# Deeper prefetch in the expert-FFN tile pipeline: `RA` row loads moved three tiles earlier, normalise, transpose and hi/lo split one tile earlier, with more buffer slots and a longer unrolled head

A Trainium2 kernel in raw Bass, reviewed for correctness before it was run.

## The reference

~~~python
import numpy as np
import jax
import jax.numpy as jnp
def _softmax(x, axis=-1):
    return jax.nn.softmax(x, axis=axis)
def _gelu(x):
    return jax.nn.gelu(x, approximate=True)
def _silu(x):
    return jax.nn.silu(x)
def _sigmoid(x):
    return jax.nn.sigmoid(x)
def _layernorm(x, axis=-1, eps=1e-05):
    m = jnp.mean(x, axis=axis, keepdims=True)
    v = jnp.var(x, axis=axis, keepdims=True)
    return (x - m) / jnp.sqrt(v + eps)
def _scatter_add(tgt, idx, src, axis=0):
    return tgt.at[idx].add(src)
def _segment_sum(src, seg, n):
    return jax.ops.segment_sum(src, seg, n)
kernel_name = 'mk_adj_ffn_d1_adj_r2_2a3826'
def setup_inputs(seed: int=0):
    np.random.seed(seed)
    _w = jnp.asarray
    def _rec_inputs():
        import jax
        import jax.numpy as jnp
        _gk = jax.random.key(seed)
        x = -0.0002928 + 1 * jax.random.normal(jax.random.fold_in(_gk, 1), (64, 128, 128), jnp.float32)
        _a = jax.random.bernoulli(jax.random.fold_in(_gk, 2), 0.03125, (64, 128, 128))
        _a = jnp.logical_or(_a, jnp.swapaxes(_a, -1, -2))
        _a = jnp.logical_or(_a, jnp.eye(128, dtype=bool))
        adj = _a.astype(jnp.int32)
        return (x, adj)
    x, adj = _rec_inputs()
    def _L0_gnn_setup():
        import jax, jax.numpy as jnp
        import numpy as np
        key = jax.random.key(seed)
        k1, k2, k3, k4 = jax.random.split(key, 4)
        B, N, F, U = (8, 1024, 128, 128)
        x = jax.random.normal(k1, (B, N, F), dtype=jnp.float32)
        adj = jax.random.randint(k2, (B, N, N), 0, 2, dtype=jnp.int32)
        W_msg = jax.random.normal(k3, (F, U), dtype=jnp.float32) / np.sqrt(F)
        W_upd = jax.random.normal(k4, (F, U), dtype=jnp.float32) / np.sqrt(F)
        bias = jnp.zeros((U,), dtype=jnp.float32)
        return {'x': x, 'adj': adj, 'W_msg': W_msg, 'W_upd': W_upd, 'bias': bias}
    _L0_gnn_all = _L0_gnn_setup()
    _L0_gnn_in = {k: v for k, v in _L0_gnn_all.items() if k in ('W_msg', 'W_upd', 'bias')}
    del _L0_gnn_all
    def _L0_ffn_setup():
        import jax, jax.numpy as jnp
        import numpy as np
        TOP_K = 2
        LN_EPS = 1e-05
        key = jax.random.key(seed)
        ks = jax.random.split(key, 8)
        B, S, D, E, H = (16, 512, 128, 8, 512)
        x = jax.random.normal(ks[0], (B, S, D), dtype=jnp.float32)
        Wr = jax.random.normal(ks[1], (D, E), dtype=jnp.float32) * 0.1
        br = jnp.zeros((E,), dtype=jnp.float32)
        ln_g = jnp.ones((E, D), dtype=jnp.float32)
        ln_b = jnp.zeros((E, D), dtype=jnp.float32)
        W1 = jax.random.normal(ks[2], (E, D, H), dtype=jnp.float32) * (1.0 / np.sqrt(D))
        b1 = jnp.zeros((E, H), dtype=jnp.float32)
        W2 = jax.random.normal(ks[3], (E, H, D), dtype=jnp.float32) * (1.0 / np.sqrt(H))
        b2 = jnp.zeros((E, D), dtype=jnp.float32)
        return {'x': x, 'Wr': Wr, 'br': br, 'ln_g': ln_g, 'ln_b': ln_b, 'W1': W1, 'b1': b1, 'W2': W2, 'b2': b2}
    _L0_ffn_all = _L0_ffn_setup()
    _L0_ffn_in = {k: v for k, v in _L0_ffn_all.items() if k in ('Wr', 'br', 'ln_g', 'ln_b', 'W1', 'b1', 'W2', 'b2')}
    del _L0_ffn_all
    return {'x': x, 'adj': adj, 'L0_gnn_W_msg': _L0_gnn_in['W_msg'], 'L0_gnn_W_upd': _L0_gnn_in['W_upd'], 'L0_gnn_bias': _L0_gnn_in['bias'], 'L0_ffn_Wr': _L0_ffn_in['Wr'], 'L0_ffn_br': _L0_ffn_in['br'], 'L0_ffn_ln_g': _L0_ffn_in['ln_g'], 'L0_ffn_ln_b': _L0_ffn_in['ln_b'], 'L0_ffn_W1': _L0_ffn_in['W1'], 'L0_ffn_b1': _L0_ffn_in['b1'], 'L0_ffn_W2': _L0_ffn_in['W2'], 'L0_ffn_b2': _L0_ffn_in['b2']}
def reference(x, adj, L0_gnn_W_msg, L0_gnn_W_upd, L0_gnn_bias, L0_ffn_Wr, L0_ffn_br, L0_ffn_ln_g, L0_ffn_ln_b, L0_ffn_W1, L0_ffn_b1, L0_ffn_W2, L0_ffn_b2):
    import jax
    import jax.numpy as jnp
    def _L0_gnn_ref(x, adj, W_msg, W_upd, bias):
        import jax, jax.numpy as jnp
        import numpy as np
        a = adj.astype(x.dtype)
        h = jnp.einsum('bnf,fu->bnu', x, W_msg)
        msg_sum = jnp.einsum('bij,biu->bju', a, h)
        deg = jnp.sum(a, axis=1)
        messages = jnp.where(deg[..., None] > 0, msg_sum / jnp.maximum(deg, 1.0)[..., None], 0.0)
        out = jnp.einsum('bnf,fu->bnu', x, W_upd) + messages + bias
        return jax.nn.relu(out)
    def _L0_ffn_ref(x, Wr, br, ln_g, ln_b, W1, b1, W2, b2):
        import jax, jax.numpy as jnp
        import numpy as np
        TOP_K = 2
        LN_EPS = 1e-05
        B, S, D = x.shape
        N = B * S
        xt = x.reshape(N, D)
        logits = xt @ Wr + br
        probs = jax.nn.softmax(logits, axis=-1)
        top_p, top_idx = jax.lax.top_k(probs, TOP_K)
        weights = top_p / top_p.sum(axis=-1, keepdims=True)
        mu = xt.mean(axis=-1, keepdims=True)
        var = ((xt - mu) ** 2).mean(axis=-1, keepdims=True)
        xn = (xt - mu) * jax.lax.rsqrt(var + LN_EPS)
        xe = xn[None, :, :] * ln_g[:, None, :] + ln_b[:, None, :]
        h = jax.nn.gelu(jnp.einsum('end,edh->enh', xe, W1) + b1[:, None, :], approximate=False)
        y = jnp.einsum('enh,ehd->end', h, W2) + b2[:, None, :]
        y_tok = jnp.transpose(y, (1, 0, 2))
        sel = jnp.take_along_axis(y_tok, top_idx[:, :, None], axis=1)
        out = (weights[:, :, None] * sel).sum(axis=1)
        return out.reshape(B, S, D)
    x = x + _L0_gnn_ref(_layernorm(x, axis=-1), adj, L0_gnn_W_msg, L0_gnn_W_upd, L0_gnn_bias)
    x = x + _L0_ffn_ref(_layernorm(x, axis=-1), L0_ffn_Wr, L0_ffn_br, L0_ffn_ln_g, L0_ffn_ln_b, L0_ffn_W1, L0_ffn_b1, L0_ffn_W2, L0_ffn_b2)
    return x
_drawn_inputs = setup_inputs
def setup_inputs(seed=0):
    import zlib
    import numpy as np
    out = dict(_drawn_inputs(seed))
    spreads = {'L0_gnn_bias': (0.0, 0.1),
     'L0_ffn_br': (0.0, 0.1),
     'L0_ffn_ln_g': (1.0, 0.2),
     'L0_ffn_ln_b': (0.0, 0.1),
     'L0_ffn_b1': (0.0, 0.1),
     'L0_ffn_b2': (0.0, 0.1)}
    factors = {}
    for name, (base, spread) in spreads.items():
        noise = np.random.default_rng([zlib.crc32(name.encode()), seed]).standard_normal(out[name].shape)
        drawn = base * np.exp(spread * noise) if base else spread * noise
        out[name] = jnp.asarray(drawn.astype(out[name].dtype))
    for name, factor in factors.items():
        out[name] = (out[name] * factor).astype(out[name].dtype)
    return out
~~~

## The kernel before

This version passed the check below.

Parts that the change does not touch are left out, as marked.

~~~python
import numpy as np
import concourse.bass as bass
from concourse import mybir
from contextlib import ExitStack
F32, F16, BF16, I32 = mybir.dt.float32, mybir.dt.float16, mybir.dt.bfloat16, mybir.dt.int32
ALU = mybir.AluOpType
ACT = mybir.ActivationFunctionType
AX = mybir.AxisListType
P = 128
B, N, D = 64, 128, 128
E, H = 8, 512
C = H // P
TOKENS = B * N
EPS = 1e-5
G = 8
HG = G // 2
STEPS = B // G
PAIRS = [(a, b) for a in range(E) for b in range(a + 1, E)]
NP = len(PAIRS)
SEG = TOKENS + P
PAD_SEG = NP * SEG
TILES = TOKENS // P + NP - 1
MU, RS, WA, WB, TOK, ROW = D, D + 1, D + 2, D + 3, D + 4, D + 8
BIG = -3.0e38
# ... lines 25 to 35 left out
def moe_gnn(nc, x, adj, W_msg, W_upd, bias, Wr, br, ln_g, ln_b, W1, b1, W2, b2, out):
    ctx = ExitStack()
    with ctx:
        def sb(name, shape, dt):
            return ctx.enter_context(nc.sbuf_tensor(name, shape, dt))
        def sem(name):
            return ctx.enter_context(nc.semaphore(name))
        rows = nc.dram_tensor("rows", (PAD_SEG + P, ROW), F32, kind="Internal").ap()
# ... lines 44 to 63 left out
        w2f = sb("w2f", [P, E, C, D], F32)
        w1h = [sb(f"w1h{c}", [P, E, P], F16) for c in range(C)]
        w1l = [sb(f"w1l{c}", [P, E, P], F16) for c in range(C)]
        w2h = [sb(f"w2h{c}", [P, E, D], F16) for c in range(C)]
        w2l = [sb(f"w2l{c}", [P, E, D], F16) for c in range(C)]
        b1c = [sb(f"b1c{c}", [P, E], F32) for c in range(C)]
        small_rows = sb("small_rows", [2 * E + E * C, P], F32)
        small_cols = sb("small_cols", [P, 2 * E + E * C], F32)
        b2row = sb("b2row", [2, E, D], F32)
        b2sc = sb("b2sc", [2, E, D], F32)
        b2hi = sb("b2hi", [2, E, D], F16)
        b2t = sb("b2t", [P, E, D], F16)
        b2hi32 = sb("b2hi32", [2, E, D], F32)
        halfsel = sb("halfsel", [2, 1], F32)
        ones2 = sb("ones2", [P, P], F16)
        b1s = sb("b1s", [P, C, E], F32)
        gsc = sb("gsc", [P, E], F32)
# ... lines 81 to 84 left out
        X = sb("X", [P, 2, G, D], F32)
        ADJ = sb("ADJ", [P, 2, G, N], I32)
        AF = sb("AF", [P, G, N], F32)
        XN = sb("XN", [P, G, D], F32)
        XNT = sb("XNT", [P, 2, HG * P], F32)
        AGT = sb("AGT", [P, 2, HG * P], F32)
        U = sb("U", [P, 2, HG, D], F32)
        T = sb("T", [P, 2, HG, D], F32)
        SR = sb("SR", [P, 2, G, ROW], F32)
        XT = sb("XT", [P, G, D], F32)
        XTT = sb("XTT", [P, 2, HG * P], F32)
# ... lines 96 to 104 left out
        L = sb("L", [P, 4, G, E], F32)
        rt = sb("rt", [P, 20, G], F32)
        oh = sb("oh", [P, G, NP], BF16)
        pre = sb("pre", [P, G + 1, NP], BF16)
        rk = sb("rk", [P, G, NP], F32)
        pos = sb("pos", [P, 2, G], I32)
        cntf = sb("cntf", [P, NP], F32)
        cnti = sb("cnti", [P, NP], I32)
        ntf = sb("ntf", [P, NP], F32)
        inc = sb("inc", [P, 2, NP], F32)
        tw = sb("tw", [P, 4, NP], F32)
        fld = sb("fld", [P, 4], F32)
        experts = sb("experts", [1, P, 4], I32)
        tile_row = sb("tile_row", [1, P], I32)
        fill = sb("fill", [1, NP], I32)
        RA = sb("RA", [P, 4, ROW], F32)
        RC = sb("RC", [P, 4, ROW], F32)
        xs = sb("xs", [P, 2, D], F32)
        xh = sb("xh", [P, 2, P], F16)
        xl = sb("xl", [P, 2, P], F16)
        gl = sb("gl", [P, 4, H], F32)
        hh = sb("hh", [P, 4, H], F16)
        hl = sb("hl", [P, 4, H], F16)
        o = sb("o", [P, 4, D], F32)
        o1 = sb("o1", [P, 2, D], F32)
        bank = [ctx.enter_context(nc.psum_tensor(f"bank{i}", [P, 512], F32)) for i in range(8)]
        consts = sem("consts")
        gnn_w = sem("gnn_w")
        ffn_w = sem("ffn_w")
        x_in = [sem(f"x_in{i}") for i in range(2)]
        adj_in = [sem(f"adj_in{i}") for i in range(2)]
        dve = sem("dve_done")
        setup_pe = sem("setup_pe")
        amax_in = sem("amax_in")
        amax_out = sem("amax_out")
# ... lines 140 to 152 left out
        weights_ready = sem("weights_ready")
        ra_in = [sem(f"ra_in{i}") for i in range(4)]
        rc_in = [sem(f"rc_in{i}") for i in range(4)]
        xs_ready, xtb_done, xh_ready, xl_ready = sem("xs_ready"), sem("xtb_done"), sem("xh_ready"), sem("xl_ready")
        z_done, g_ready, h_ready, y_done = sem("z_done"), sem("g_ready"), sem("h_ready"), sem("y_done")
        o_ready = sem("o_ready")
        passed = sem("passed")
        stored = [sem(f"stored{i}") for i in range(4)]
        block = ctx.enter_context(nc.Block())
        N_GNN_W = 5 + HG
        N_FFN_W = 6
        def wait_alone(eng, semaphore, value):
            eng.wait_ge(semaphore, value)
            eng.sem_inc(passed, 1)
        def live(j, lag, n):
            return not isinstance(j, int) or 0 <= j - lag < n
        def late(j, k):
            return not isinstance(j, int) or j - k >= 0
        def stage_a(step):
            for j in range(STEPS + 2):
                step(j, j // 2, j % 2)
        B_FIRST = 4
        B_TURNS = (TILES - 3 - B_FIRST) // 4
        B_LAST = B_FIRST + 4 * B_TURNS
        def stage_b(eng, step, last, rebase=None):
            for t in range(B_FIRST):
                step(t, t // 4, t % 4)
            with eng.Fori(1, 1 + B_TURNS) as i:
                if rebase:
                    rebase(i)
                for k in range(4):
                    step(4 * i + k, i, k)
            if rebase:
                rebase(1 + B_TURNS)
            for t in range(B_LAST, last):
                step(t, t // 4, t % 4)
        def load_experts(eng, t, n):
            return nc.values_load_multi_w_load_instructions(
                experts[0:1, bass.ds(t, 1), 0:n].rearrange("o t f -> o (t f)"), engines=[eng.engine], min_val=0,
                max_val=E - 1, skip_runtime_bounds_check_because="an expert's index times 0 or 1")[1]
        @block.sync
        def _(sp):
            def load(j, jh, par):
                if not live(j, 0, STEPS):
                    return
                if late(j, 2):
                    wait_alone(sp, x2_ready, 2 * (j - 1))
                    wait_alone(sp, adj_f32, j - 1)
                sp.dma_start(X[:, par], x[bass.ds(j * G, G)].rearrange("g n f -> n g f"))\
                    .then_inc(x_in[par], 16)
                sp.dma_start(ADJ[:, par], adj[bass.ds(j * G, G)].rearrange("g n f -> n g f"))\
                    .then_inc(adj_in[par], 16)
            for j in range(STEPS):
                load(j, j // 2, j % 2)
            sp.wait_ge(consts, N_CONSTS)
            sp.dma_start(rows[PAD_SEG:PAD_SEG + P, :], padrow[:, :]).then_inc(padded, 16)
            sp.wait_ge(fill_ready, 1)
            with sp.Fori(0, NP) as i:
                at = sp.value_load(fill[0:1, bass.ds(i, 1)], min_val=0, max_val=PAD_SEG - P)
                sp.dma_start(rows[bass.ds(at, P), :], padrow[:, :]).then_inc(padded, 16)
            for par in range(2):
                sp.wait_ge(scattered[par], 16 * G * STEPS // 2)
            sp.wait_ge(padded, 16 * (NP + 1))
            sp.wait_ge(tab_ready, 6)
            def tile_loads(t, th, q):
                if live(t, 0, TILES):
                    at = sp.value_load(tile_row[0:1, bass.ds(t, 1)], min_val=0, max_val=PAD_SEG)
                    if late(t, 4):
                        wait_alone(sp, xs_ready, t - 3)
                    sp.dma_start(RA[:, q], rows[bass.ds(at, P), :]).then_inc(ra_in[q], 16)
                    if late(t, 4):
                        wait_alone(sp, o_ready, t - 3)
                        wait_alone(sp, stored[q], 16 * th)
                    sp.dma_start(RC[:, q], rows[bass.ds(at, P), :]).then_inc(rc_in[q], 16)
            stage_b(sp, tile_loads, TILES)
            for q in range(4):
                sp.wait_ge(stored[q], 16 * len(range(q, TILES, 4)))
        @block.gpsimd
        def _(pool):
            n = [0]
            def const(instruction):
                instruction.then_inc(consts, 1)
                n[0] += 1
            def settle():
                pool.wait_ge(consts, n[0])
            const(pool.memset(ident[:], 0.0))
            const(pool.memset(ones_f[:], 1.0))
            const(pool.memset(ones_row[:], 1.0))
            const(pool.memset(tri[:], 1.0))
            const(pool.memset(ones_b[:], 1.0))
# ... lines 243 to 254 left out
            const(pool.iota(rev[:], pattern=[[0, G], [-1, E]], base=E, channel_multiplier=0,
                            allow_small_or_imprecise_dtypes=True))
            off = 0
            for a in range(E - 1):
                k = E - 1 - a
                const(pool.iota(keys[:, :, off:off + k], pattern=[[0, G], [-1, k]],
                                base=E * (E - a) + E - (a + 1), channel_multiplier=0,
                                allow_small_or_imprecise_dtypes=True))
                const(pool.iota(exp_a[:, off:off + k], pattern=[[0, k]], base=a, channel_multiplier=0,
                                allow_small_or_imprecise_dtypes=True))
                const(pool.iota(exp_b[:, off:off + k], pattern=[[1, k]], base=a + 1, channel_multiplier=0,
                                allow_small_or_imprecise_dtypes=True))
                off += k
            const(pool.iota(rowb[:], pattern=[[0, G], [SEG, NP]], base=0, channel_multiplier=0,
                            allow_small_or_imprecise_dtypes=True))
            const(pool.iota(tcol[:], pattern=[[0, 1]], base=0, channel_multiplier=1,
                            allow_small_or_imprecise_dtypes=True))
            const(pool.iota(halfsel[:], pattern=[[0, 1]], base=0, channel_multiplier=1,
                            allow_small_or_imprecise_dtypes=True))
            const(pool.iota(tok[:], pattern=[[P, G]], base=0, channel_multiplier=1,
                            allow_small_or_imprecise_dtypes=True))
            const(pool.iota(padrow[:, TOK:TOK + 1].bitcast(I32), pattern=[[0, 1]], base=TOKENS,
                            channel_multiplier=0))
# ... lines 278 to 281 left out
            def step(j, jh, par):
                if live(j, 0, STEPS):
                    pool.wait_ge(ve1_ready, j + 1)
                    if late(j, 1):
                        pool.wait_ge(xn_ready, G * j)
                    pool.tensor_tensor(r1[:], ve1[:], nhalf[:, 0:G], ALU.pow).then_inc(r1_ready, 1)
                if live(j, 1, STEPS):
                    pool.wait_ge(ve2_ready, j)
                    if late(j, 2):
                        pool.wait_ge(xt_ready, (G + 1) * (j - 1))
                    pool.tensor_tensor(r2[:].rearrange("p a g -> p (a g)"), ve2[:].rearrange("p a g -> p (a g)"),
                                       nhalf[:], ALU.pow).then_inc(r2_ready, 1)
                if live(j, 2, STEPS):
                    wait_alone(pool, pos_ready, j - 1)
                    for g in range(G):
                        pool.indirect_dma_start(rows[:, :], bass.IndirectOffsetOnAxis(ap=pos[:, par, g:g + 1], axis=0),
                                                SR[:, par, g, :], None).then_inc(scattered[par], 16)
                    pool.wait_ge(scattered[par], 16 * G * jh)
                    pool.sem_inc(rows_free, 1)
            stage_a(step)
            def store(t, th, q):
                if live(t, 0, TILES):
                    wait_alone(pool, o_ready, t + 1)
                    pool.indirect_dma_start(
                        out[:, :], bass.IndirectOffsetOnAxis(ap=RC[:, q, TOK:TOK + 1].bitcast(I32), axis=0),
                        o[:, q, :], None, bounds_check=TOKENS - 1, oob_is_err=False).then_inc(stored[q], 16)
            stage_b(pool, store, TILES)
        @block.scalar
        def _(act):
# ... lines 311 to 324 left out
            def step(j, jh, par):
# ... lines 326 to 328 left out
                if live(j, 0, STEPS):
                    act.wait_ge(adj_in[par], 16 * (jh + 1))
                    if late(j, 1):
                        act.wait_ge(ta_done, 2 * j)
                    nc.scalar.activation(AF[:], ADJ[:, par], ACT.Copy).then_inc(adj_f32, 1)
                    for h in range(2):
                        act.wait_ge(ta_done, 2 * j + h + 1)
                        if late(j, 1):
                            act.wait_ge(s2_done, 2 * (j - 1) + h + 1)
                        nc.scalar.activation(XNT[:, h], bank[0][:], ACT.Copy).then_inc(xnt_ready, 1)
                        nc.scalar.activation(AGT[:, h], bank[1][:], ACT.Copy).then_inc(xnt_ready, 1)
                    for h in range(2):
                        act.wait_ge(s2_done, 2 * j + h + 1)
                        if late(j, 1):
                            act.wait_ge(msg_used, HG * (2 * (j - 1) + h + 1))
                        nc.scalar.activation(U[:, h].rearrange("p g d -> p (g d)"), bank[2][:], ACT.Copy)\
                            .then_inc(u_ready, 1)
                if live(j, 1, STEPS):
                    for h in range(2):
                        act.wait_ge(xt_done, 2 * (j - 1) + h + 1)
                        if late(j, 2):
                            act.wait_ge(lg_done, 2 * (j - 2) + h + 1)
                        nc.scalar.activation(XTT[:, h], bank[0][:], ACT.Copy).then_inc(xtt_ready, 1)
            stage_a(step)
            def tile(t, th, q):
                def high(t, q):
                    act.wait_ge(xtb_done, t + 1)
                    nc.scalar.activation(xh[:, q % 2], bank[6 + q % 2][:, 0:P], ACT.Copy).then_inc(xh_ready, 1)
                def gelu(t, q, k, ex):
                    u = 2 * t + k
                    z = 2 * (q % 2) + k
                    wait_alone(act, z_done, u + 1)
                    for c in range(C):
                        nc.scalar.activation(gl[:, z, c * P:(c + 1) * P], bank[z][:, c * P:(c + 1) * P], ACT.Gelu,
                                             bias=b1c[c][:, bass.ds(ex, 1)], scale=sc[:, 2:3])\
                            .then_inc(g_ready, 1)
                if isinstance(t, int) and t == 0:
                    act.wait_ge(weights_ready, 1)
                    act.wait_ge(tab_ready, 6)
                    high(t, q)
                if live(t, 0, TILES):
                    ex = load_experts(act, t, 2)
                    for c in range(C):
                        for k in range(2):
                            act.lower_ap(b1c[c][:, bass.ds(ex[k], 1)])
                    gelu(t, q, 0, ex[0])
                if live(t, -1, TILES):
                    high(t + 1, (q + 1) % 4)
                if live(t, 0, TILES):
                    gelu(t, q, 1, ex[1])
            stage_b(act, tile, TILES)
        @block.tensor
        def _(pe):
            mm = nc.tensor.matmul
            pe.wait_ge(consts, N_CONSTS)
            pe.wait_ge(ffn_w, 16 * N_FFN_W)
            ns = 2 * E + E * C
            nc.tensor.transpose(bank[7][:, 0:ns], small_rows[:, :], ident[0:ns, 0:ns]).then_inc(setup_pe, 1)
            pe.wait_ge(dve, 1)
            for e in range(E):
                for c in range(C):
                    mm(bank[6][:, c * E + e:c * E + e + 1], w1f[:, e, c * P:(c + 1) * P], small_cols[:, E + e:E + e + 1],
                       start=True, stop=True).then_inc(setup_pe, 1)
            pe.wait_ge(gnn_w, 16 * N_GNN_W)
            def step(j, jh, par):
                if live(j, 2, STEPS):
                    pe.wait_ge(oh_ready, j - 1)
                    if late(j, 3):
                        pe.wait_ge(pos_ready, j - 2)
                    mm(bank[7][:, 0:G * NP], tri[:], oh[:].rearrange("p g n -> p (g n)"), start=True, stop=False)
                    mm(bank[7][:, 0:G * NP], ones_b[:], pre[:, 0:G].rearrange("p g n -> p (g n)"), start=False,
                       stop=True).then_inc(rank_done, 1)
                if live(j, 0, STEPS):
                    for h in range(2):
                        pe.wait_ge(xn_ready, G * j + HG * (h + 1))
                        if h == 0:
                            pe.wait_ge(adj_f32, j + 1)
                            if late(j, 1):
                                pe.wait_ge(deg_used, j)
                            if late(j, 2):
                                pe.wait_ge(xtt_ready, 2 * (j - 1))
                        if h == 1 or late(j, 1):
                            pe.wait_ge(xnt_ready, 2 * (2 * j + h))
                        for g in range(HG):
                            gg = h * HG + g
                            nc.tensor.transpose(bank[0][:, g * P:(g + 1) * P], XN[:, gg, :], ident[:])
                            mm(bank[1][:, g * P:(g + 1) * P], XN[:, gg, :], AF[:, gg, :], start=True, stop=True)
                            last = mm(bank[5][:, gg:gg + 1], AF[:, gg, :], ones_f[:], start=True, stop=True)
                        last.then_inc(ta_done, 1)
                    for h in range(2):
                        pe.wait_ge(xnt_ready, 2 * (2 * j + h + 1))
                        if h == 1 or late(j, 1):
                            pe.wait_ge(u_ready, 2 * j + h)
                        if late(j, 1):
                            pe.wait_ge(msg_used, HG * (2 * (j - 1) + h + 1))
                        mm(bank[2][:], ones_row[:], bias_row[:].rearrange("o g d -> o (g d)"), start=True, stop=False)
                        for g in range(HG):
                            mm(bank[2][:, g * P:(g + 1) * P], XNT[:, h, g * P:(g + 1) * P], wupd[:], start=False,
                               stop=(g == HG - 1))
                        for g in range(HG):
                            last = mm(bank[3 + h][:, g * P:(g + 1) * P], AGT[:, h, g * P:(g + 1) * P], wmsg[:],
                                      start=True, stop=True)
                        last.then_inc(s2_done, 1)
                if live(j, 1, STEPS):
                    for h in range(2):
                        pe.wait_ge(xt_ready, (G + 1) * (j - 1) + HG * (h + 1))
                        if h == 0:
                            if live(j, 0, STEPS):
                                pe.wait_ge(xnt_ready, 2 * (2 * j + 2))
                            elif late(j, 2):
                                pe.wait_ge(xtt_ready, 2 * (j - 1))
                        else:
                            pe.wait_ge(xtt_ready, 2 * (j - 1) + 1)
                        for g in range(HG):
                            last = nc.tensor.transpose(bank[0][:, g * P:(g + 1) * P], XT[:, h * HG + g, :], ident[:])
                        last.then_inc(xt_done, 1)
                    for h in range(2):
                        pe.wait_ge(xtt_ready, 2 * (j - 1) + h + 1)
                        if late(j, 2):
                            pe.wait_ge(lg_used, j - 1)
                        for g in range(HG):
                            gg = h * HG + g
                            last = mm(bank[6][:, gg * E:(gg + 1) * E], XTT[:, h, g * P:(g + 1) * P], wr[:],
                                      start=True, stop=True)
                        last.then_inc(lg_done, 1)
            stage_a(step)
            pe.wait_ge(pos_ready, STEPS)
            mm(bank[7][:, 0:NP], ones_b[:], pre[:, 0], start=True, stop=True).then_inc(total_done, 1)
            pe.wait_ge(fld_ready, 1)
            for f in range(3):
                mm(bank[5][0:1, f * P:(f + 1) * P], fld[:, f:f + 1], ident[:], start=True, stop=True)\
                    .then_inc(fld_row, 1)
            pe.wait_ge(weights_ready, 1)
            pe.wait_ge(tab_ready, 6)
            def turn(t, q):
                pe.wait_ge(xs_ready, t + 1)
                nc.tensor.transpose(bank[6 + q % 2][:, 0:P], xs[:, q % 2, :], ident[:]).then_inc(xtb_done, 1)
            def up(t, q, k, ex):
                z = 2 * (q % 2) + k
                if k == 0:
                    pe.wait_ge(xl_ready, t + 1)
                for c in range(C):
                    zz = bank[z][:, c * P:(c + 1) * P]
                    wh = w1h[c][:, bass.ds(ex, 1), :]
                    mm(zz, wh, xh[:, q % 2], start=True, stop=False)
                    mm(zz, wh, xl[:, q % 2], start=False, stop=False)
                    last = mm(zz, w1l[c][:, bass.ds(ex, 1), :], xh[:, q % 2], start=False, stop=True)
                last.then_inc(z_done, 1)
            def down(t, q, k, ex):
                u, z = 2 * t + k, 2 * (q % 2) + k
                pe.wait_ge(h_ready, 2 * (u + 1))
                y = bank[4 + q % 2][:, k * D:(k + 1) * D]
                mm(y, ones2[:], b2t[:, bass.ds(ex, 1), :], start=True, stop=False)
                for c in range(C):
                    mm(y, hh[:, z, c * P:(c + 1) * P], w2h[c][:, bass.ds(ex, 1), :], start=False, stop=False)
                    mm(y, hh[:, z, c * P:(c + 1) * P], w2l[c][:, bass.ds(ex, 1), :], start=False, stop=False)
                    last = mm(y, hl[:, z, c * P:(c + 1) * P], w2h[c][:, bass.ds(ex, 1), :], start=False,
                              stop=(c == C - 1))
                last.then_inc(y_done, 1)
            def addresses_up(ex):
                for c in range(C):
                    for w in (w1h, w1l):
                        pe.lower_ap(w[c][:, bass.ds(ex, 1), :], for_matmul_weights=True)
            def addresses_down(ex):
                pe.lower_ap(b2t[:, bass.ds(ex, 1), :])
                for c in range(C):
                    for w in (w2h, w2l):
                        pe.lower_ap(w[c][:, bass.ds(ex, 1), :])
            def tile(t, th, q):
                if isinstance(t, int) and t == 0:
                    turn(t, q)
                ex = load_experts(pe, t, 4)
                if live(t, 0, TILES):
                    addresses_up(ex[0])
                    up(t, q, 0, ex[0])
                if live(t, -1, TILES):
                    turn(t + 1, (q + 1) % 4)
                if live(t, 1, TILES):
                    addresses_down(ex[2])
                    down(t - 1, (q + 3) % 4, 0, ex[2])
                if live(t, 0, TILES):
                    addresses_up(ex[1])
                    up(t, q, 1, ex[1])
                if live(t, 1, TILES):
                    addresses_down(ex[3])
                    down(t - 1, (q + 3) % 4, 1, ex[3])
            stage_b(pe, tile, TILES + 1)
        @block.vector
        def _(v):
            ts, tt, stt = nc.vector.tensor_scalar, nc.vector.tensor_tensor, nc.vector.scalar_tensor_tensor
            done = Done(v, dve)
            v.wait_ge(consts, N_CONSTS)
# ... lines 521 to 523 left out
            v.wait_ge(gnn_w, 16 * N_GNN_W)
            m = done(nc.vector.tensor_reduce(amw[:], w1f[:], AX.X, ALU.max, apply_absolute_value=True))
            done(nc.vector.tensor_reduce(amax[:, 1:2], w2f[:].rearrange("p e c d -> p (e c d)"), AX.X, ALU.max,
                                         apply_absolute_value=True))
            done(nc.vector.tensor_reduce(amax[0:2, 3:4], b2row[:].rearrange("p e d -> p (e d)"), AX.X, ALU.max,
                                         apply_absolute_value=True))
            v.wait_ge(setup_pe, 1 + E * C)
            m = done(tt(b1s[:], bank[6][:, 0:E * C].rearrange("p (c e) -> p c e", c=C),
                        small_cols[:, 2 * E:].rearrange("p (e c) -> p c e", c=C), ALU.add))
            done.wait(m)
            for c in range(C):
                done(nc.vector.tensor_copy(b1c[c][:], b1s[:, c]))
            done(nc.vector.tensor_reduce(amax[:, 2:3], b1s[:].rearrange("p c e -> p (c e)"), AX.X, ALU.max, apply_absolute_value=True))
            m = done(tt(amw[:], amw[:], small_cols[:, 0:E], ALU.mult))
            done.wait(m)
            nc.vector.tensor_reduce(amax[:, 0:1], amw[:], AX.X, ALU.max, apply_absolute_value=True)\
                .then_inc(amax_in, 1)
            v.wait_ge(amax_out, 1)
# ... lines 542 to 574 left out
            for c in range(C):
                done(tt(w1l[c][:], w1f[:, :, c * P:(c + 1) * P], w1h[c][:], ALU.subtract))
                done(stt(w2l[c][:], w2f[:, :, c], sc[:, 4:5], w2h[c][:], ALU.mult, ALU.subtract))
            m = done(tt(b2hi32[:], b2sc[:], b2hi[:], ALU.subtract))
            done.wait(m)
            m = done(tt(b2hi32[:], b2hi32[:], b2hi[:], ALU.subtract))
            done.wait(m)
            stt(b2t[0:2].rearrange("p e d -> p (e d)"), b2hi32[:].rearrange("p e d -> p (e d)"), halfsel[:, 0:1],
                b2hi[:].rearrange("p e d -> p (e d)"), ALU.mult, ALU.add).then_inc(weights_ready, 1)
            l, q1, o1_, q2 = (L[:, i] for i in range(4))
            m1, k1, m2, k2, hi, key, gap, ex, den, w1_, w2_, sw, dw, sdw, lo = (rt[:, i] for i in range(15))
            shape = [P, G, E]
            def wide(a):
                return a.unsqueeze(2).to_broadcast(shape)
            def step(j, jh, par):
                if live(j, 2, STEPS):
# ... lines 591 to 607 left out
                    done.wait(m)
                    tt(gap, m2, m1, ALU.subtract).then_inc(gap_ready, 1)
                    m = done(tt(q1, q2, wide(m2), ALU.is_equal))
                    done.wait(m)
# ... lines 612 to 683 left out
                if live(j, 1, STEPS):
# ... lines 685 to 688 left out
                    for g in range(G):
                        ts(XT[:, g], SR[:, p1, g, 0:D], mv2[:, g, 0:1], r2[:, 0, g:g + 1], ALU.subtract, ALU.mult)\
                            .then_inc(xt_ready, 1)
                    nc.vector.tensor_copy(SR[:, p1, :, RS], r2[:, 1]).then_inc(xt_ready, 1)
                if live(j, 2, STEPS):
# ... lines 694 to 701 left out
                    done.wait(m)
                    m = done(tt(dw, w2_, w1_, ALU.subtract))
                    done.wait(m)
                    m = done(tt(sdw, sw, dw, ALU.mult))
                    done.wait(m)
                    done(tt(SR[:, par, :, WA], w1_, sdw, ALU.add))
                    done(tt(SR[:, par, :, WB], w2_, sdw, ALU.subtract))
                    done(nc.vector.tensor_copy(SR[:, par, :, TOK].bitcast(I32), tok[:]))
                    v.wait_ge(rank_done, j - 1)
# ... lines 711 to 733 left out
            while s < NP:
# ... lines 735 to 737 left out
                a, s = 1 - a, 2 * s
            last = inc[:, a]
            m = done(tt(tw[:, 0], last, ntf[:], ALU.subtract))
            done.wait(m)
            done(ts(tw[:, 1], tw[:, 0], tcol[:, 0:1], None, ALU.is_le))
            m = done(ts(tw[:, 2], last, tcol[:, 0:1], None, ALU.is_gt))
            done.wait(m)
            m = done(tt(tw[:, 1], tw[:, 1], tw[:, 2], ALU.mult))
            m = done(ts(tw[:, 3], tw[:, 0], tcol[:, 0:1], -float(P), ALU.subtract, ALU.mult))
            done.wait(m)
            m = done(tt(tw[:, 3], tw[:, 3], rowb[:, 0], ALU.add))
            done.wait(m)
            m = done(ts(tw[:, 3], tw[:, 3], float(PAD_SEG), None, ALU.subtract))
            done.wait(m)
            m = done(tt(tw[:, 3], tw[:, 3], tw[:, 1], ALU.mult))
# ... lines 753 to 758 left out
            done.wait(m)
            ts(fld[:, 2:3], fld[:, 2:3], float(PAD_SEG), None, ALU.add).then_inc(fld_ready, 1)
            v.wait_ge(fld_row, 3)
            for k in range(2):
                nc.vector.tensor_copy(experts[:, :, k], bank[5][0:1, k * P:(k + 1) * P]).then_inc(tab_ready, 1)
                nc.vector.tensor_copy(experts[:, 1:, 2 + k], bank[5][0:1, k * P:(k + 1) * P - 1])\
                    .then_inc(tab_ready, 1)
            nc.vector.memset(experts[:, 0, 2:4], 0).then_inc(tab_ready, 1)
            nc.vector.tensor_copy(tile_row[:], bank[5][0:1, 2 * P:3 * P]).then_inc(tab_ready, 1)
            def normal(t, th, q):
                v.wait_ge(ra_in[q], 16 * (th + 1))
                ts(xs[:, q % 2], RA[:, q, 0:D], RA[:, q, MU:MU + 1], RA[:, q, RS:RS + 1], ALU.subtract, ALU.mult)\
                    .then_inc(xs_ready, 1)
            def low(t, q):
                v.wait_ge(xh_ready, t + 1)
                tt(xl[:, q % 2], bank[6 + q % 2][:, 0:P], xh[:, q % 2], ALU.subtract).then_inc(xl_ready, 1)
            def high_half(t, q, k):
                u, z = 2 * t + k, 2 * (q % 2) + k
                v.wait_ge(g_ready, C * (u + 1))
                ts(hh[:, z], gl[:, z], sc[:, 5:6], None, ALU.mult).then_inc(h_ready, 1)
            def low_half(t, q, k):
                u, z = 2 * t + k, 2 * (q % 2) + k
                v.wait_ge(h_ready, 2 * u + 1)
                stt(hl[:, z], gl[:, z], sc[:, 5:6], hh[:, z], ALU.mult, ALU.subtract).then_inc(h_ready, 1)
            def combine_a(t, th, q):
                v.wait_ge(y_done, 2 * (t + 1))
                v.wait_ge(rc_in[q], 16 * (th + 1))
                done(stt(o1[:, q % 2], bank[4 + q % 2][:, 0:D], RC[:, q, WA:WA + 1], RC[:, q, 0:D], ALU.mult,
                         ALU.add))
            def combine_b(t, th, q, a_done):
                done.wait(a_done)
                stt(o[:, q], bank[4 + q % 2][:, D:2 * D], RC[:, q, WB:WB + 1], o1[:, q % 2], ALU.mult, ALU.add)\
                    .then_inc(o_ready, 1)
            def tile(t, th, q):
                q2, th2 = (q + 2) % 4, th - (1 if q < 2 else 0)
                if isinstance(t, int) and t == 0:
                    normal(0, 0, 0)
                    normal(1, 0, 1)
                    low(0, 0)
                if live(t, 2, TILES):
                    combine_a(t - 2, th2, q2)
                    a_done = done.base + done.n
                if live(t, 0, TILES):
                    high_half(t, q, 0)
                if live(t, 2, TILES):
                    combine_b(t - 2, th2, q2, a_done)
                if live(t, 0, TILES):
                    low_half(t, q, 0)
                if live(t, -1, TILES):
                    low(t + 1, (q + 1) % 4)
                if live(t, 0, TILES):
                    high_half(t, q, 1)
                if live(t, -2, TILES):
                    normal(t + 2, th + (1 if q >= 2 else 0), q2)
                if live(t, 0, TILES):
                    low_half(t, q, 1)
            b0 = [done.base + done.n, 0]
            def rebase_b(i):
                done.rebase(b0[0] + (B_FIRST - 2) + (i - 1) * 4)
            stage_b(v, tile, TILES + 2, rebase_b)
N_CONSTS = 12 + 3 + 3 * (E - 1) + 5
RMAX = bass.bass_isa.ReduceOp.max
_INS = ["x", "adj", "L0_gnn_W_msg", "L0_gnn_W_upd", "L0_gnn_bias", "L0_ffn_Wr", "L0_ffn_br", "L0_ffn_ln_g",
        "L0_ffn_ln_b", "L0_ffn_W1", "L0_ffn_b1", "L0_ffn_W2", "L0_ffn_b2"]
def kernel(**inputs):
    import numpy as _np
    import concourse.bacc as _bacc
    from concourse.bass_utils import run_bass_kernel_spmd as _run
    nc = _bacc.Bacc("TRN2", target_bir_lowering=False, num_devices=1)
    arrays, args = {}, []
    for name in _INS:
        a = _np.ascontiguousarray(inputs[name])
        arrays[f"in_{name}"] = a
        args.append(nc.dram_tensor(f"in_{name}", a.shape, mybir.dt.from_np(a.dtype), kind="ExternalInput").ap())
    out = nc.dram_tensor("out_rows", (TOKENS, D), F32, kind="ExternalOutput").ap()
    moe_gnn(nc, *args, out)
    r = _run(nc, [arrays], core_ids=[0])
    return r.results[0]["out_rows"].reshape(B, N, D)
~~~

## The change

The FFN stage runs a software pipeline over 91 token tiles on five engines. The change takes the transpose and the fp16 high/low split of a tile's input two tiles ahead of its first matmul instead of one, normalises three tiles ahead, and loads the `RA` rows three tiles ahead of the `RC` rows. `xh` and `xl` grow to four slots so both halves survive the longer lead. The unrolled head grows to eight tiles, and a helper `near` computes the neighbouring tile's index, turn and slot.

~~~diff
--- before.py
+++ after.py
@@ -119,10 +119,10 @@
         fill = sb("fill", [1, NP], I32)
         RA = sb("RA", [P, 4, ROW], F32)
         RC = sb("RC", [P, 4, ROW], F32)
         xs = sb("xs", [P, 2, D], F32)
-        xh = sb("xh", [P, 2, P], F16)
-        xl = sb("xl", [P, 2, P], F16)
+        xh = sb("xh", [P, 4, P], F16)
+        xl = sb("xl", [P, 4, P], F16)
         gl = sb("gl", [P, 4, H], F32)
         hh = sb("hh", [P, 4, H], F16)
         hl = sb("hl", [P, 4, H], F16)
         o = sb("o", [P, 4, D], F32)
@@ -170,11 +170,13 @@
             return not isinstance(j, int) or j - k >= 0
         def stage_a(step):
             for j in range(STEPS + 2):
                 step(j, j // 2, j % 2)
-        B_FIRST = 4
+        B_FIRST = 8
         B_TURNS = (TILES - 3 - B_FIRST) // 4
         B_LAST = B_FIRST + 4 * B_TURNS
+        def near(t, th, q, k):
+            return t + k, th + (q + k) // 4, (q + k) % 4
         def stage_b(eng, step, last, rebase=None):
             for t in range(B_FIRST):
                 step(t, t // 4, t % 4)
             with eng.Fori(1, 1 + B_TURNS) as i:
@@ -213,19 +215,26 @@
             for par in range(2):
                 sp.wait_ge(scattered[par], 16 * G * STEPS // 2)
             sp.wait_ge(padded, 16 * (NP + 1))
             sp.wait_ge(tab_ready, 6)
-            def tile_loads(t, th, q):
+            def load_rows(t, th, q):
                 if live(t, 0, TILES):
                     at = sp.value_load(tile_row[0:1, bass.ds(t, 1)], min_val=0, max_val=PAD_SEG)
-                    if late(t, 4):
-                        wait_alone(sp, xs_ready, t - 3)
-                    sp.dma_start(RA[:, q], rows[bass.ds(at, P), :]).then_inc(ra_in[q], 16)
                     if late(t, 4):
                         wait_alone(sp, o_ready, t - 3)
                         wait_alone(sp, stored[q], 16 * th)
                     sp.dma_start(RC[:, q], rows[bass.ds(at, P), :]).then_inc(rc_in[q], 16)
-            stage_b(sp, tile_loads, TILES)
+                t3, _, q3 = near(t, th, q, 3)
+                if live(t, -3, TILES):
+                    load_ra(t3, q3)
+            def load_ra(t, q):
+                at = sp.value_load(tile_row[0:1, bass.ds(t, 1)], min_val=0, max_val=PAD_SEG)
+                if late(t, 4):
+                    wait_alone(sp, xs_ready, t - 3)
+                sp.dma_start(RA[:, q], rows[bass.ds(at, P), :]).then_inc(ra_in[q], 16)
+            for t in range(3):
+                load_ra(t, t)
+            stage_b(sp, load_rows, TILES)
             for q in range(4):
                 sp.wait_ge(stored[q], 16 * len(range(q, TILES, 4)))
         @block.gpsimd
         def _(pool):
@@ -352,9 +361,9 @@
             stage_a(step)
             def tile(t, th, q):
                 def high(t, q):
                     act.wait_ge(xtb_done, t + 1)
-                    nc.scalar.activation(xh[:, q % 2], bank[6 + q % 2][:, 0:P], ACT.Copy).then_inc(xh_ready, 1)
+                    nc.scalar.activation(xh[:, q], bank[6 + q % 2][:, 0:P], ACT.Copy).then_inc(xh_ready, 1)
                 def gelu(t, q, k, ex):
                     u = 2 * t + k
                     z = 2 * (q % 2) + k
                     wait_alone(act, z_done, u + 1)
@@ -364,17 +373,18 @@
                             .then_inc(g_ready, 1)
                 if isinstance(t, int) and t == 0:
                     act.wait_ge(weights_ready, 1)
                     act.wait_ge(tab_ready, 6)
-                    high(t, q)
+                    high(0, 0)
+                    high(1, 1)
                 if live(t, 0, TILES):
                     ex = load_experts(act, t, 2)
                     for c in range(C):
                         for k in range(2):
                             act.lower_ap(b1c[c][:, bass.ds(ex[k], 1)])
                     gelu(t, q, 0, ex[0])
-                if live(t, -1, TILES):
-                    high(t + 1, (q + 1) % 4)
+                if live(t, -2, TILES):
+                    high(t + 2, (q + 2) % 4)
                 if live(t, 0, TILES):
                     gelu(t, q, 1, ex[1])
             stage_b(act, tile, TILES)
         @block.tensor
@@ -469,11 +479,11 @@
                     pe.wait_ge(xl_ready, t + 1)
                 for c in range(C):
                     zz = bank[z][:, c * P:(c + 1) * P]
                     wh = w1h[c][:, bass.ds(ex, 1), :]
-                    mm(zz, wh, xh[:, q % 2], start=True, stop=False)
-                    mm(zz, wh, xl[:, q % 2], start=False, stop=False)
-                    last = mm(zz, w1l[c][:, bass.ds(ex, 1), :], xh[:, q % 2], start=False, stop=True)
+                    mm(zz, wh, xh[:, q], start=True, stop=False)
+                    mm(zz, wh, xl[:, q], start=False, stop=False)
+                    last = mm(zz, w1l[c][:, bass.ds(ex, 1), :], xh[:, q], start=False, stop=True)
                 last.then_inc(z_done, 1)
             def down(t, q, k, ex):
                 u, z = 2 * t + k, 2 * (q % 2) + k
                 pe.wait_ge(h_ready, 2 * (u + 1))
@@ -495,15 +505,16 @@
                     for w in (w2h, w2l):
                         pe.lower_ap(w[c][:, bass.ds(ex, 1), :])
             def tile(t, th, q):
                 if isinstance(t, int) and t == 0:
-                    turn(t, q)
+                    turn(0, 0)
+                    turn(1, 1)
                 ex = load_experts(pe, t, 4)
                 if live(t, 0, TILES):
                     addresses_up(ex[0])
                     up(t, q, 0, ex[0])
-                if live(t, -1, TILES):
-                    turn(t + 1, (q + 1) % 4)
+                if live(t, -2, TILES):
+                    turn(t + 2, (q + 2) % 4)
                 if live(t, 1, TILES):
                     addresses_down(ex[2])
                     down(t - 1, (q + 3) % 4, 0, ex[2])
                 if live(t, 0, TILES):
@@ -770,9 +781,9 @@
                 ts(xs[:, q % 2], RA[:, q, 0:D], RA[:, q, MU:MU + 1], RA[:, q, RS:RS + 1], ALU.subtract, ALU.mult)\
                     .then_inc(xs_ready, 1)
             def low(t, q):
                 v.wait_ge(xh_ready, t + 1)
-                tt(xl[:, q % 2], bank[6 + q % 2][:, 0:P], xh[:, q % 2], ALU.subtract).then_inc(xl_ready, 1)
+                tt(xl[:, q], bank[6 + q % 2][:, 0:P], xh[:, q], ALU.subtract).then_inc(xl_ready, 1)
             def high_half(t, q, k):
                 u, z = 2 * t + k, 2 * (q % 2) + k
                 v.wait_ge(g_ready, C * (u + 1))
                 ts(hh[:, z], gl[:, z], sc[:, 5:6], None, ALU.mult).then_inc(h_ready, 1)
@@ -789,13 +800,15 @@
                 done.wait(a_done)
                 stt(o[:, q], bank[4 + q % 2][:, D:2 * D], RC[:, q, WB:WB + 1], o1[:, q % 2], ALU.mult, ALU.add)\
                     .then_inc(o_ready, 1)
             def tile(t, th, q):
-                q2, th2 = (q + 2) % 4, th - (1 if q < 2 else 0)
+                _, th2, q2 = near(t, th, q, -2)
                 if isinstance(t, int) and t == 0:
                     normal(0, 0, 0)
                     normal(1, 0, 1)
                     low(0, 0)
+                    low(1, 1)
+                    normal(2, 0, 2)
                 if live(t, 2, TILES):
                     combine_a(t - 2, th2, q2)
                     a_done = done.base + done.n
                 if live(t, 0, TILES):
@@ -803,14 +816,14 @@
                 if live(t, 2, TILES):
                     combine_b(t - 2, th2, q2, a_done)
                 if live(t, 0, TILES):
                     low_half(t, q, 0)
-                if live(t, -1, TILES):
-                    low(t + 1, (q + 1) % 4)
+                if live(t, -2, TILES):
+                    low(t + 2, q2)
                 if live(t, 0, TILES):
                     high_half(t, q, 1)
-                if live(t, -2, TILES):
-                    normal(t + 2, th + (1 if q >= 2 else 0), q2)
+                if live(t, -3, TILES):
+                    normal(*near(t, th, q, 3))
                 if live(t, 0, TILES):
                     low_half(t, q, 1)
             b0 = [done.base + done.n, 0]
             def rebase_b(i):
~~~

## The check

The check is the build for the chip, then a run in the instruction-level simulator with its race detector on. The run must end, and the outputs must be finite and agree with the reference within bounds. The ways it can end:

A. it passes
B. a data race: two accesses to the same memory (SBUF, PSUM or DRAM) that nothing orders, a PSUM bank conflict among them
C. a semaphore race: a wait that different increments can meet, or an increment or clear that is not ordered with a wait and can change what the wait sees
D. deadlock or hang: instructions wait on each other for ever, whether the build finds the cycle, the simulator stops, or the run times out
E. NaN or inf turns up in an output or on the way
F. wrong values: finite, but they differ from the reference by more than the check allows
G. a read of memory that was never written or still holds another tile's data, or an access out of bounds
H. the build refuses the kernel: no space, an operand or instruction that the hardware rules do not allow, or a check of the builder such as low-precision accumulation
I. the chip stops the program with an error

## The review, before the run

**Shifted schedule, taken tile by tile (as if every tile ran once, in order)**

- `xs` (2 slots): `normal(t+3)` overwrites the slot that `turn(t+1)` read. `low(t+2)` precedes it on the vector engine and waits `xh_ready >= t+3`. That implies `turn(t+2)` is done. Safe.
- `bank[6 + q % 2]`: `turn(t+2)` follows `up(t, q, 0, …)`, which waits `xl_ready >= t+1`, so `low(t)` has read the bank. Safe.
- `xh`/`xl` (4 slots): `high(t+2)` and `low(t+2)` reuse the slot of tile t-2. Each sits behind `z_done >= 2t+1`, directly or through `g_ready`, so `up(t-2)` is over. Safe.
- Banks 0 to 3: `low(t)` now comes after `high_half(t-2, …, 0)`, so `gelu(t-2, 0)` has left its bank before `up(t, 0)`. For k=1, `turn(t+2)` or `down(t-1, 0)` covers `gelu(t-2, 1)`. Safe.
- `gl`, `hh`, `hl`: `down(t-2)` in the previous PE step still orders them; banks 4 and 5: the `h_ready` that `down(t)` waits for comes after `combine_b(t-2)`. Safe.
- `RA`: `load_ra(t+3)` waits `xs_ready >= t`, so `normal(t-1)` has read the slot. Safe.
- Start: `turn(0)`, `turn(1)`, `high(0)`, `high(1)`, `low(0)`, `low(1)`, `normal(2)` form no cycle.
- `near` with k = -2 and 3 gives the right turn and slot for all four q. The extra SBUF is 1 KiB per partition. Shapes and dtypes are unchanged.

**Trip arithmetic, the least trusted place**

`B_FIRST = 8` gives `B_TURNS = (91 - 3 - 8) // 4 = 20` and `B_LAST = 88`. The head runs t = 0..7. The loop is still `with eng.Fori(1, 1 + B_TURNS) as i:` with `step(4 * i + k, i, k)`.

With i = 1..20 the loop runs t = 4..83, and the tail runs 88 onward. Tiles 4 to 7 are therefore run twice and 84 to 87 never. The old head of four matched a loop start of 1; a head of eight needs 2.

The total number of increments stays right: 8 + 80 + 3 = 91 per engine. Each `RA` slot also gets 23, 23, 23 and 22 loads. `done.rebase` counts trips, so it stays consistent too. No wait asks for more than arrives, so a hang is unlikely.

Inside the loop, however, every wait computed from t or th is four tiles too low, and the slot handshakes no longer protect anything.

**First consequence, on the sync engine**

- Head step 7 passes `o_ready >= 4` and `stored[3] >= 16`, then `xs_ready >= 7` for `load_ra(10)`.
- Loop i=1, k=0 is t=4. It waits `o_ready >= 1` and `stored[0] >= 16`, both already met, and issues `sp.dma_start(RC[:, q], …)` into `RC[:, 0]` again.
- The first load of tile 4 into that slot is consumed by `combine_a(4)` and `combine_b(4)` at vector step 6. Of the `o_ready` counts: Only `o_ready >= 5` would show that, and sync has seen 4.
- Nothing orders the second DMA write against the vector reads.
- The rest of the turn also goes straight through. `RC[:, 1..3]` are rewritten after `o_ready >= 2, 3, 4`, and `RA[:, 2]` is rewritten with row block 10 just after the first copy was issued.

The duplicate bytes happen to be equal at first, but the accesses are still unordered.

The same duplicates put two DMAs in flight on one `rc_in[q]`. The vector wait `16 * (th + 1)` can then be met by either, so a semaphore race is the nearest alternative report. The data conflict arises when the second DMA writes, before its increment.

Later in the loop, `o`, `xs` and the PSUM banks also lose their ordering. Without a race detector the output would still be wrong, because tiles 84 to 87 are never computed or stored.

Chances: A 0.02, B 0.72, C 0.14, D 0.04, E 0.01, F 0.04, G 0.02, H 0.01, I 0.00.

Forecast: B.

## The result

The version failed with a data race.

~~~text
RaceCondition: Single-core race (core 0)
WRITE(RC) without proper synchronization with prior op READ(RC) which is DVE instruction #985, but this WRITE is only synchronized with DVE instructions through #979. The current op is SDMA packets on HWDGE queue of SP (qSPDynamicHW) engines 0,1,2,3,4,5,6,7,8,9,10,11,12,13,14,15 (#64 on engine 0).
Prior Instruction I-6510 : DVE TensorScalarPtr wait:S[rc_in0]>=32 out=[dt.float32@o1_set:[[256, 128], [1, 128]]] in=[dt.float32@bank4_set:[[512, 128], [1, 128]], dt.float32@RC_set+130:[[544, 128], [1, 1]], dt.float32@RC_set:[[544, 128], [1, 128]]] op0=AluOpType.mult reverse0=False op1=AluOpType.add reverse1=False apply_transpose=False is_tensor_scalar_addr=False is_scalar_tensor_tensor=True is_tensor_tensor_scan=False negate_second_output=False  update:S[dve_done]++1
Current Instruction I-452 :  SP DMACopy out=[dt.float32@RC_set:[[544, 128], [1, 136]], R64[SP_bcreg0_lo:SP_bcreg0_hi]] in=[dt.float32@rows_set:R[SP_tmp_450][[136, 128], [1, 136]], R64[SP_bcreg0_lo:SP_bcreg0_hi]] queue=qSPDynamicHW mode=Copy oob_is_err=True cce_op=AluOpType.bypass single_packet=False ant_dge_precooked=True  update:S[rc_in0]+=16
~~~

## The repair

A later version passed the same check. Against the failing version:

~~~diff
--- before.py
+++ after.py
@@ -173,25 +173,25 @@
                 step(j, j // 2, j % 2)
         B_FIRST = 8
         B_TURNS = (TILES - 3 - B_FIRST) // 4
         B_LAST = B_FIRST + 4 * B_TURNS
         def near(t, th, q, k):
             return t + k, th + (q + k) // 4, (q + k) % 4
         def stage_b(eng, step, last, rebase=None):
             for t in range(B_FIRST):
                 step(t, t // 4, t % 4)
-            with eng.Fori(1, 1 + B_TURNS) as i:
+            with eng.Fori(B_FIRST // 4, B_LAST // 4) as i:
                 if rebase:
                     rebase(i)
                 for k in range(4):
                     step(4 * i + k, i, k)
             if rebase:
-                rebase(1 + B_TURNS)
+                rebase(B_LAST // 4)
             for t in range(B_LAST, last):
                 step(t, t // 4, t % 4)
         def load_experts(eng, t, n):
             return nc.values_load_multi_w_load_instructions(
                 experts[0:1, bass.ds(t, 1), 0:n].rearrange("o t f -> o (t f)"), engines=[eng.engine], min_val=0,
                 max_val=E - 1, skip_runtime_bounds_check_because="an expert's index times 0 or 1")[1]
         @block.sync
         def _(sp):
             def load(j, jh, par):
@@ -821,19 +821,19 @@
                     low(t + 2, q2)
                 if live(t, 0, TILES):
                     high_half(t, q, 1)
                 if live(t, -3, TILES):
                     normal(*near(t, th, q, 3))
                 if live(t, 0, TILES):
                     low_half(t, q, 1)
             b0 = [done.base + done.n, 0]
             def rebase_b(i):
-                done.rebase(b0[0] + (B_FIRST - 2) + (i - 1) * 4)
+                done.rebase(b0[0] + 4 * i - 2)
             stage_b(v, tile, TILES + 2, rebase_b)
 N_CONSTS = 12 + 3 + 3 * (E - 1) + 5
 RMAX = bass.bass_isa.ReduceOp.max
 _INS = ["x", "adj", "L0_gnn_W_msg", "L0_gnn_W_upd", "L0_gnn_bias", "L0_ffn_Wr", "L0_ffn_br", "L0_ffn_ln_g",
         "L0_ffn_ln_b", "L0_ffn_W1", "L0_ffn_b1", "L0_ffn_W2", "L0_ffn_b2"]
 def kernel(**inputs):
     import numpy as _np
     import concourse.bacc as _bacc
     from concourse.bass_utils import run_bass_kernel_spmd as _run
~~~

## Which parts matter

Each of these was run through the same check:

- only the part of the repair at lines 182 to 182 (from `with eng.Fori(1, 1 + B_TURNS) as i:`) of the failing version: deadlocked ("DeadlockException: Deadlock detected! / simulate(): machine quiescent with 9 timeline(s) still parked — deadlock: /   core 0 I-1021: parked on SemWait { wait: SyncWait { sync_type: semaphore, id: 160, ant_name: Some("o_ready"), wait_mode: sem_ge_imm, wait_value: Some(7), wait_reg: None }, receive_overhead_ns: 8 }")
- only the part of the repair at lines 188 to 188 (from `rebase(1 + B_TURNS)`) of the failing version: failed with a data race, as before
- only the part of the repair at lines 830 to 830 (from `done.rebase(b0[0] + (B_FIRST - 2) + (i - 1) * 4)`) of the failing version: failed with a data race, as before
- the repair without its part at lines 182 to 182 (from `with eng.Fori(1, 1 + B_TURNS) as i:`) of the failing version: failed with a data race, as before
- the repair without its part at lines 188 to 188 (from `rebase(1 + B_TURNS)`) of the failing version: failed with a data race ("RaceCondition: Single-core race (core 0) / READ(o1) without proper synchronization with prior op WRITE(o1) which is DVE instruction #1641, but this READ is only synchronized with DVE instructions through #1638. / Prior Instruction I-6727 : DVE TensorScalarPtr wait:S[rc_in2]>=352 out=[dt.float32@o1_set:[[256, 128], [1, 128]]] in=[dt.float32@bank4_set:[[512, 128], [1, 128]], dt.float32@RC_set+402:[[544, 128], [1, 1]], dt.float32@RC_set+272:[[544, 128], [1, 128]]] op0=AluOpType.mult reverse0=False op1=AluOpType.add reverse1=False apply_transpose=False is_te")
- the repair without its part at lines 830 to 830 (from `done.rebase(b0[0] + (B_FIRST - 2) + (i - 1) * 4)`) of the failing version: deadlocked ("DeadlockException: Deadlock detected! / simulate(): machine quiescent with 9 timeline(s) still parked — deadlock: /   core 0 I-1021: parked on SemWait { wait: SyncWait { sync_type: semaphore, id: 160, ant_name: Some("o_ready"), wait_mode: sem_ge_imm, wait_value: Some(7), wait_reg: None }, receive_overhead_ns: 8 }")

## Why

The unrolled head was raised to eight tiles by `B_FIRST = 8`, but the loop kept its old start: `with eng.Fori(1, 1 + B_TURNS) as i:` around `step(4 * i + k, i, k)`. With TILES = 91, `B_TURNS` is 20 and `B_LAST` is 88. The head runs tiles 0 to 7, the loop 4 to 83, the tail from 88 on. Tiles 4 to 7 run twice, 84 to 87 never, and every loop wait computed from `t` or `th` is four tiles too low.

**The message, counted out.** The sync block issues 16 loads of `X` and `ADJ`, 29 pad writes, 3 early `load_ra` and 16 head loads, 64 DMAs in all. Counted from 0, the tool's "#64 on engine 0" is the first DMA of trip i=1: the `RC[:, 0]` load at t=4.

That load waits for `o_ready` >= 1 and `stored[0]` >= 16. The strongest vector fact sync already holds is `o_ready` >= 4 from head step 7, which is `combine_b(3)` in vector head step 5.

The named reader waits for `rc_in0` >= 32, that is 16 * (1 + 1): `combine_a(4)` in vector head step 6. After `combine_b(3)` come `low_half`, `low`, `high_half`, `normal`, `low_half` and then `combine_a(4)`, the sixth. That is the tool's gap from #979 to #985. A wait for `o_ready` >= 5, which the right index, tile 8, asks for, would have covered the read.

**The repair.** Line 182, `Fori(B_FIRST // 4, B_LAST // 4)`, is `Fori(2, 22)`. The loop then runs tiles 8 to 87, each once, and the waits name the right tile. This removes the reported race at its cause. All three runs without this line still fail with a data race as before.

Line 182 alone is not enough, because the `rebase` formula was tied to a start of 1. `combine_a` is the only `done` per step, so the head leaves `b0[0] + 6`. At i=2 the old formula gives `b0[0] + 10`, four too many. In vector code order `combine_a(6)` comes first and brings the real count to `b0[0] + 7`. `combine_b(6)` then waits for `b0[0] + 11`. The missing increments belong to `combine_a(7)` to `combine_a(10)`, later in the same engine's code, so the vector engine waits for itself.

The printed wait, `o_ready` at the immediate value 7, fits Pool's head store of tile 6. That store needs `combine_b(6)`. Both runs that took line 182 without line 830 stop there. Line 830, `b0[0] + 4 * i - 2`, gives `b0[0] + 6` at i=2.

Line 188 sets the base for the tail. With the new formula, `rebase(1 + B_TURNS)` is `rebase(21)` and gives `b0[0] + 82` instead of 86. `combine_b(86)` in tail step 88 then waits four counts too low and reads `o1` before `combine_a(86)` is known to be done. The run without line 188 reports this: its writer waits for `rc_in2` >= 352, that is 16 * 22, tile 86. It is instruction #1641, and 985 + 82 steps of 8 is 1641.

So line 182 cures the reported fault, and lines 830 and 188 keep the `dve` count in step with the new index. In the failing version the old `rebase` was consistent with its loop. The four-slot `xh` and `xl`, `near` and the changed prefetch distances stay as they were in the passing version.

**Not settled.** The body of `Done` is among the lines left out. The other eight parked timelines and the full text of the races called "as before" are not printed. What values the failing version would have produced was not run.

## On a chip

By the code it would do harm on a chip. In trip i=1 `up(4)` reads `xh[:, 0]`, where the head's `high` had already put tile 8, while the experts are tile 4's. Nothing fixes whether `RC[:, 0]` holds tile 4's or tile 8's rows when they are combined, since the loop's load of tile 8 waits only for `o_ready` >= 5 and `stored[0]` >= 32, which the head already meets. Where the two tiles' experts differ, wrong results can reach `out`. This rests on the code alone and was not run.

## The review in hindsight

The review was right, and the deciding step was comparing the head's length with the loop's first tile: "Tiles 4 to 7 are therefore run twice and 84 to 87 never." It then named the access that the tool reported: the second load of tile 4 into `RC[:, 0]` against `combine_a(4)`, with "Only `o_ready >= 5` would show that, and sync has seen 4."

Two statements were weaker.

"Without a race detector the output would still be wrong, because tiles 84 to 87 are never computed or stored" does not hold as given. `TILES` is an upper bound for 28 expert pairs. A surplus tile points at `PAD_SEG`, whose token index `TOKENS` is dropped by `bounds_check=TOKENS - 1, oob_is_err=False`, so tiles 84 to 87 may be padding. The firmer reason is that the second pass over tile 4 applies tile 4's experts to the input prefetched for tile 8.

"a head of eight needs 2" is right but only part of the remedy: a start of 2 with the old `rebase` formula deadlocks. The review had noted that `done.rebase` counts trips, which was the clue.

## What to carry to other kernels

When the unrolled head of a software pipeline changes length, work out the first and last index of head, loop and tail with numbers and check that each index occurs once. Matching totals of increments prove nothing here, since repeated tiles can make up for skipped ones. Then recompute every expression that takes the loop variable as a trip count, such as a semaphore base: a base too high made an in-order engine wait for its own later work, and one too low left a read unordered with the write before it.
